# A change to a kernel

A Trainium2 kernel in raw Bass. Each change is traced through the code before it is run; then its result is given, and at the end why.

## The inputs

From the reference program:

~~~python
kernel_name = 'mk_macaron_d2_jaxref_r8_340bd6'
~~~

The reference program's inputs, by name, type and shape:

~~~text
L0_attn_x: float32 [2, 512, 256]
L0_attn_W_in: float32 [1024, 256]
L0_attn_conv_w: float32 [512, 4]
L0_attn_conv_b: float32 [512]
L0_attn_W_x: float32 [160, 512]
L0_attn_W_dt: float32 [512, 128]
L0_attn_b_dt: float32 [512]
L0_attn_A_log: float32 [512, 16]
L0_attn_Dp: float32 [512]
L0_attn_W_out: float32 [256, 512]
L0_ffn_W1: float32 [1024, 256]
L0_ffn_W2: float32 [256, 1024]
L0_ffn_W3: float32 [1024, 256]
L1_attn_Wq: float32 [256, 256]
L1_attn_bq: float32 [256]
L1_attn_Wk: float32 [256, 256]
L1_attn_bk: float32 [256]
L1_attn_Wv: float32 [256, 256]
L1_attn_bv: float32 [256]
L1_attn_Wo: float32 [256, 256]
L1_attn_bo: float32 [256]
L1_ffn_gate_w: float32 [8, 256]
L1_ffn_w1: float32 [8, 256, 176]
L1_ffn_w2: float32 [8, 176, 256]
L1_ffn_w3: float32 [8, 256, 176]
L1_ffn_sw1: float32 [256, 176]
L1_ffn_sw2: float32 [176, 256]
L1_ffn_sw3: float32 [256, 176]
~~~

## The kernel

This version passes the check below. Parts that the changes do not touch are left out, as marked.

~~~python
import concourse.bass as bass
from concourse import mybir
from contextlib import ExitStack
import numpy as np
F32 = mybir.dt.float32
BF16 = mybir.dt.bfloat16
F32R = mybir.dt.float32r
ALU = mybir.AluOpType
ACT = mybir.ActivationFunctionType
AX = mybir.AxisListType
P = 128
NB, T, D = 2, 512, 256
TC, DC = T // P, D // P
FH = 1024
FM = FH // P
DI, DS, DTR, DCONV = 512, 16, 128, 4
EC = DI // P
NE, EH = 8, 176
RC = NE * EH // P
MH = (NE + 1) * EH
MM = -(-MH // P)
LAST_ROWS = MH - (MM - 1) * P
MOE_ORDER = list(range(RC, MM)) + list(range(RC))
NH, HD = 16, 16
SLOTS = 6
Q_RUNS = ((0, 3), (1, 2), (2, 1))
# ... lines 27 to 30 left out
TILE_AT = [0, 512, 1024, 512 + TILE_COLS[1]]
PT_COLS = sum(TILE_COLS)
# ... lines 33 to 36 left out
HEAD = 4
HALVES = 2
HH = NH // HALVES
# ... lines 40 to 42 left out
FFN0, MAMBA, FFN1, MOE0, ATTN, MOE1 = range(6)
# ... lines 44 to 51 left out
CF = {"ident": (0, 128), "hadamard": (128, 256), "lower": (256, 320)}
# ... lines 53 to 56 left out
def build(nc, x, W_in, conv_w, conv_b, W_x, W_dt, b_dt, A_log, Dp, W_out, W1, W2, W3, Wq, bq, Wk, bk,
          Wv, bv, Wo, bo, gate_w, w1, w2, w3, sw1, sw2, sw3, const_f, const_b, aux_q, aux_k, out):
    ctx = ExitStack()
    with ctx:
# ... lines 61 to 67 left out
        xnT_hi, xnT_lo = xnT[:, 0:NB * DC * T], xnT[:, NB * DC * T:]
# ... lines 69 to 74 left out
        sigT = sb("sigT", T)
# ... lines 76 to 78 left out
        with nc.sbuf_tensor("shared", [P, SHARED], F32) as shared:
# ... lines 80 to 89 left out
        def bank(i, n=1):
            return PS[:, i * 512:(i + n) * 512]
        def cut(region, at, n, dt=F32):
# ... lines 93 to 100 left out
        ident, hadamard, lower = (const_of(cf, CF, n) for n in ("ident", "hadamard", "lower"))
# ... lines 102 to 155 left out
        q32, a = cut(shared, a, DC * T)
        k32, a = cut(shared, a, DC * T)
# ... lines 158 to 176 left out
        ld = {n: sem("ld_" + n) for n in ("x", "const", "W1", "W3", "W2", "Win", "Wx", "Wdt", "Wout", "attn",
# ... lines 178 to 184 left out
        xnT_high, xnT_ev = sem("xnT_high"), sem("xnT_ev")
        down_done, resid_done = sem("down_done"), sem("resid_done")
        dve_chain = sem("dve_chain")
        stored = sem("stored")
        def stage_sems(stage, names):
            return {n: sem(f"s{stage}_{n}") for n in names}
        S = {}
        for st in (FFN0, FFN1):
            S[st] = stage_sems(st, ("up", "silu", "prod", "high", "hid", "used"))
        for st in (MOE0, MOE1):
            S[st] = stage_sems(st, ("up", "silu", "prod", "high", "hid", "used", "score", "sig", "sigt", "comb", "combt",
                                    "combT", "cb", "mixed"))
        S[MAMBA] = stage_sems(MAMBA, ("xp", "z", "ini", "tap", "xc", "zs", "dt", "dtT", "bc", "stack", "dl", "abs",
                                      "e", "ln", "u", "sp", "dx", "dx_p", "col0", "B", "C", "cev", "dA", "mul",
                                      "scan", "hc", "ys", "yf"))
        TAPS = sorted(((c, DCONV - 2 - i) for c in range(EC) for i in range(DCONV - 1)),
                      key=lambda ct: (2 * ct[0] + (DCONV - 2 - ct[1]) * 1.5, ct[0]))
# ... lines 202 to 208 stand in the diff
        REST = {n: i + 1 for i, n in enumerate(("q32", "k_1", "q_1", "k_2", "q_2"))}
        def cast_at(b, c, name):
            return b * (DC * len(CAST)) + (c * len(CAST) + CAST[name])
        def rest_at(b, c, name):
            return b * (DC * len(REST)) + (c * len(REST) + REST[name])
        HEADED = {"DVE": [resid_done, S[MAMBA]["mul"], S[MAMBA]["scan"], S[ATTN]["max"], S[ATTN]["otok"]]
                  + [S[st][n] for st in (FFN0, FFN1, MOE0, MOE1) for n in ("hid", "prod")],
                  "ACT": [S[MAMBA]["cev"], S[ATTN]["p"], S[ATTN]["o4"]], "POOL": [S[MAMBA]["hc"]],
                  "PE": [S[MAMBA]["ys"], S[ATTN]["av"], S[ATTN]["ot"]]
                  + [S[st]["used"] for st in (FFN0, FFN1, MOE0, MOE1)]}
# ... lines 219 to 228 left out
        def add_softplus(eng, c, link, wait_for_log):
            pos, low = sp_pos[c], sp_low[c]
            dt_, x_, o = (t[:, c * T:(c + 1) * T] for t in (delta, xc, dx))
# ... lines 232 to 236 left out
        class TensorProgram:
            def __init__(self, pe):
                self.pe = pe
            def prepare(self):
                pe, n, low = self.pe, 0, []
                pe.wait_ge(ld["const"], 32)
                for name, groups in PREP:
                    pe.wait_ge(ld[PREP_LOAD[name]], PREP_COUNT[name])
# ... lines 245 to 256 left out
                for g in range(FM // 2):
# ... lines 258 to 260 left out
                    for j in range(2):
                        for k in range(DC):
                            src = w2_mix[:, k * FH + (2 * g + j) * P:k * FH + (2 * g + j + 1) * P]
                            last = nc.tensor.transpose(bank(5 + g % 2)[:, (2 * j + k) * P:(2 * j + k + 1) * P], src,
                                                       ident[:, :])
# ... lines 266 to 269 left out
                    pe.wait_ge(w2_ev, g + 1)
                    nc.tensor.matmul(bank(g), hadamard, w2_raw2[:, g * 512:(g + 1) * 512],
                                     start=True, stop=True).then_inc(had_up, 1)
            def product(self, o, lhs, rhs, start, stop):
# ... lines 274 to 285 stand in the diff
                for ch in range(DC):
                    self.norm_transpose(k, ch)
            def input_product(self, o, w, at, rows, stride, b):
                for k in range(DC):
                    cols_ = slice(k * stride + at, k * stride + at + rows)
                    x_ = bass.ds(b * DC * T + k * T, T)
                    last = self.product(o, (w[0][:, cols_], w[1][:, cols_]), (xnT_hi[:, x_], xnT_lo[:, x_]),
                                        k == 0, k == DC - 1)
                return last
            def down(self, it, chunks, bias=False):
                pe = self.pe
                pe.wait_ge(resid_done, HEAD + it)
                for tc in range(TC):
                    o = bank(5 + tc // 2)[:, (tc % 2) * D:(tc % 2 + 1) * D]
                    for i, (rows, lhs, rhs) in enumerate(chunks):
                        last = nc.tensor.matmul(o, lhs[0:rows, tc * P:(tc + 1) * P], rhs[0:rows, :],
                                                start=(i == 0), stop=(i == len(chunks) - 1 and not bias))
                    if bias:
                        last = nc.tensor.matmul(o, ones_row[0:1, :], bo_row[0:1, :], start=False, stop=True)
                last.then_inc(down_done, 1)
# ... lines 306 to 309 left out
            def down_chunk(self, s, b, count, p, rows, w2, at):
# ... lines 311 to 318 left out
                last.then_inc(s["used"] if p < count - 1 else down_done, 1)
            def ffn(self, st, b):
# ... lines 321 to 323 left out
                pe.wait_ge(xnT_ev, 2 * it + 2)
                self.open_output(it)
                for m in range(FM + 2):
# ... lines 327 to 330 left out
                    else:
                        self.norm_transpose(it + 2, m - FM)
                    if m >= 2:
                        self.down_chunk(s, b, FM, m - 2, P, W2T, (m - 2) * D)
            def moe(self, st, b):
                pe, s, it = self.pe, S[st], 2 * st + b
                split = 0 if st == MOE0 else MM
                pe.wait_ge(xnT_ev, 2 * it + 2)
# ... lines 339 to 344 stand in the diff
                        rows = LAST_ROWS if m == MM - 1 else P
                        if p != 1:
                            pe.wait_ge(s["prod"], HEAD + b * MM + max(p - 1, 0))
                        pe.wait_ge(moe_split, split + p + 1)
                        self.input_product(bank(p % 2)[0:rows, :], w1h, m * P, rows, MH, b)
                        self.input_product(bank(2 + p % 2)[0:rows, :], w3h, m * P, rows, MH, b)\
# ... lines 351 to 372 stand in the diff
                    if p >= 2:
                        d = MOE_ORDER[p - 2]
                        self.down_chunk(s, b, MM, p - 2, LAST_ROWS if d == MM - 1 else P, (w2_hi, w2_lo), d * D)
            def mamba(self, b):
                pe, s, it = self.pe, S[MAMBA], 2 * MAMBA + b
                def project(o, w, stride, at, width):
                    for k in range(EC):
                        last = nc.tensor.matmul(o[0:width, :], w[:, k * stride + at:k * stride + at + width],
# ... lines 381 to 385 left out
                pe.wait_ge(xnT_ev, 2 * it + 2)
# ... lines 387 to 416 left out
                pe.wait_ge(s["stack"], b + 1)
                broadcast_b(0, 0, 0)
                pe.wait_ge(s["abs"], (b + 1) * EC)
                for half in range(2):
                    if half:
                        pe.wait_ge(xnT_ev, 2 * it + 4)
                    for j in range(2):
                        nc.tensor.matmul(bank(SUM_BANKS[half][j]), ident_b[:, :], zero_b[:, :], start=True, stop=False)
                    def quad(q, first=False, final=False):
# ... lines 426 to 457 left out
                last.then_inc(down_done, 1)
            def attention(self, b):
                pe, s, it = self.pe, S[ATTN], 2 * ATTN + b
                pe.wait_ge(xnT_ev, 2 * it + 2)
                for n, (w, c) in enumerate(((WqT, 0), (WkT, 0), (WqT, 1), (WkT, 1), (WvT, 0), (WvT, 1))):
                    if n == 5:
# ... lines 464 to 482 stand in the diff
                                o = bank(2 * qc + j)
                                nc.tensor.matmul(o[:, 0:n], q_stack[0:MAX_ROW, bass.ds((g * 2 + j) * T + qc * P, P)],
                                                 k_stack[0:MAX_ROW, bass.ds((g * 2 + j) * T, n)],
                                                 start=True, stop=False)
                                last = nc.tensor.matmul(o[:, n - P:n], ident_b[:, :], mask_q[:, :],
                                                        start=False, stop=True)
                            last.then_inc(s["s1"], 1)
                def maxima_to_rows(half):
                    pe.wait_ge(s["mparts"], b * HALVES + half + 1)
                    w = 3 * HH * TC
# ... lines 493 to 505 stand in the diff
                    if j == 0:
                        pe.wait_ge(s["mrows"], (b + 1) * HALVES)
                        for half in range(HALVES if hq is not FIRST else 1):
                            pe.wait_ge(s[f"mstacked{half}"], (b + 1) * 16)
                    for kc in range(TC):
                        n = TILE_COLS[kc]
                        o = bank(3 * (j % 2), 3)[:, TILE_AT[kc]:TILE_AT[kc] + n]
                        keys = k_stack[0:STACK, bass.ds((hq * 4 + j) * T + kc * P, P)]
                        nc.tensor.matmul(o, keys, q_stack[0:STACK, bass.ds((hq * 4 + j) * T + kc * P, n)],
                                         start=True, stop=False)
                        last = nc.tensor.matmul(o[:, 0:P], ident_b[:, :], mask_k[:, :], start=False, stop=True)
                    last.then_inc(s["s2"], 1)
                def values(hq, j):
                    pe.wait_ge(s["p"], HEAD + b * NH + hq * 4 + (j + 1))
# ... lines 520 to 522 left out
                    for kc in range(TC):
                        n = TILE_COLS[kc]
                        at = (j % 2) * PT_COLS + TILE_AT[kc]
# ... lines 526 to 536 left out
                def group(hq, first=False, final=False):
# ... lines 538 to 540 left out
                    if not first:
# ... lines 542 to 547 left out
                    values(hq, 3)
                FIRST, groups = 0, NH // 4
                scores(FIRST, 0)
                group(FIRST, first=True)
# ... lines 552 to 557 stand in the diff
                    for tc in range(TC):
                        last = nc.tensor.transpose(bank(c)[:, tc * P:(tc + 1) * P],
                                                   o_tok[:, tc * D + c * P:tc * D + (c + 1) * P], ident[:, :])
                    last.then_inc(s["oT_up"], 1)
                pe.wait_ge(s["oT"], b * DC + DC)
                self.down(it, [(P, oT[:, c * T:(c + 1) * T], WoT[:, c * D:(c + 1) * D]) for c in range(DC)], bias=True)
        class ScalarProgram:
            def __init__(self, act):
                self.act = act
            def prepare(self):
                act, n = self.act, 0
                nc.scalar.preload_act_table(ACT.Sqrt)
                self.norm_sd(1)
                for name, groups in PREP:
                    for group, dst in zip(groups, PREP_DST[name]):
                        act.wait_ge(prep_tr, n + 1)
                        o, src = evacuation(n, dst)
                        nc.scalar.activation(o, src, ACT.Copy).then_inc(prep_ev, 1)
                        n += 1
                self.norm_evacuate(1, 0)
                for g in range(FM // 2):
                    act.wait_ge(w2_up, g + 1)
                    nc.scalar.activation(w2_raw2[:, g * 512:(g + 1) * 512], bank(5 + g % 2), ACT.Copy)\
                        .then_inc(w2_ev, 1)
                for g in range(FM // 2):
                    act.wait_ge(had_up, g + 1)
                    nc.scalar.activation(W2T[0][:, g * 512:(g + 1) * 512], bank(g), ACT.Copy).then_inc(had_hi, 1)
                act.wait_ge(ld["cols"], 16 * COL_LOADS)
# ... lines 586 to 595 stand in the diff
                self.act.wait_ge(var_ready, k)
                nc.scalar.activation(stats[:, 36:40], stats[:, 32:36], ACT.Sqrt).then_inc(sd_ready, 1)
            def gate(self, s, b, count, p, rows=P):
                act, slot = self.act, p % 2
                act.wait_ge(s["up"], b * count + p + 1)
                act.wait_ge(s["hid"], HEAD + b * count + max(p - 1, 0))
                nc.scalar.activation(gated[0:rows, slot * T:(slot + 1) * T], bank(slot)[0:rows, :], ACT.Silu)\
                    .then_inc(s["silu"], 1)
            def high(self, s, b, count, p, rows=P):
# ... lines 605 to 607 left out
                nc.scalar.activation(ring[p % RING][0][0:rows, :], gated[0:rows, slot * T:(slot + 1) * T], ACT.Copy)\
                    .then_inc(s["high"], 1)
            def ffn(self, st, b):
                act, s, it = self.act, S[st], 2 * st + b
                self.norm_sd(it + 2)
                nc.scalar.preload_act_table(ACT.Silu)
# ... lines 614 to 616 left out
                        self.gate(s, b, FM, p)
                    self.high(s, b, FM, p - 1)
                self.norm_evacuate(it + 2, 1 - b)
            def moe(self, st, b):
# ... lines 621 to 628 stand in the diff
                nc.scalar.preload_act_table(ACT.Silu)
                self.gate(s, b, MM, 0, rows(0))
                self.gate(s, b, MM, 1, rows(1))
                self.high(s, b, MM, 0, rows(0))
                for p in range(2, MM + 1):
                    if p == 2:
# ... lines 635 to 640 stand in the diff
                if st == MOE0 or b == 0:
                    self.norm_evacuate(it + 2, 1 - b)
            def mamba(self, b):
                act, s, it = self.act, S[MAMBA], 2 * MAMBA + b
                act.wait_ge(col_ready, 1)
                nc.scalar.preload_act_table(ACT.Silu)
                def chunk(t, c):
                    return t[:, c * T:(c + 1) * T]
                for c in range(EC + 2):
# ... lines 650 to 653 left out
                    if c >= 2:
                        act.wait_ge(s["tap"], tap_at(b, c - 2, 0))
                        nc.scalar.activation(chunk(xc, c - 2), chunk(xc, c - 2), ACT.Silu).then_inc(s["xc"], 1)
                for c in range(EC):
                    act.wait_ge(s["z"], b * EC + c + 1)
                    nc.scalar.activation(chunk(zs, c), bank(EC + c), ACT.Silu).then_inc(s["zs"], 1)
# ... lines 660 to 662 left out
                nc.scalar.activation(dtT, bank(0), ACT.Copy).then_inc(s["dtT"], 1)
# ... lines 664 to 684 left out
                def step(half, n, u):
                    at = (b * 2 + half) * DS + n
                    act.wait_ge(s["scan"], HEAD + at - 1)
# ... lines 688 to 693 left out
                    act.wait_ge(s["C"], at + 1)
                    act.wait_ge(s["hc"], HEAD + at - 1)
# ... lines 696 to 704 left out
            def attention(self, b):
# ... lines 706 to 708 left out
                def cast(c, name, dst, src, needs):
                    act.wait_ge(s["rest"], rest_at(b, c, needs))
                    nc.scalar.activation(dst, src, ACT.Copy).then_inc(s["cast"], 1)
                def keys(c):
                    act.wait_ge(s["qkv"], b * 6 + 2 * c + 2)
                    nc.scalar.activation(chunk(k32, c), bank(2 * c + 1), ACT.Identity, bias=c_bk[:, c:c + 1])\
                        .then_inc(s["cast"], 1)
                def split(c):
                    k, q = chunk(k32, c), chunk(q32, c)
                    act.wait_ge(s["cast"], cast_at(b, c, "k32"))
                    nc.scalar.activation(part_of(k_parts, c, 0), k, ACT.Copy).then_inc(s["cast"], 1)
                    cast(c, "q_hi", part_of(q_parts, c, 0), q, "q32")
                    cast(c, "k_mid", part_of(k_parts, c, 1), k, "k_1")
                    cast(c, "q_mid", part_of(q_parts, c, 1), q, "q_1")
                    cast(c, "k_lo", part_of(k_parts, c, 2), k, "k_2")
                    cast(c, "q_lo", part_of(q_parts, c, 2), q, "q_2")
                keys(0)
                split(0)
                keys(1)
                self.norm_sd(it + 2)
                for c in range(DC):
                    act.wait_ge(s["qkv"], b * 6 + 5 + c)
# ... lines 731 to 737 stand in the diff
                        .then_inc(s["vtok"], 1)
                split(1)
                nc.scalar.preload_act_table(ACT.Exp)
                for half in range(HALVES):
                    act.wait_ge(s["mt"], b * HALVES + half + 1)
                    nc.scalar.activation(m_rows[0:3 * HH * TC, half * P:(half + 1) * P],
                                         bank(0).bitcast(BF16)[0:3 * HH * TC, 0:P], ACT.Copy).then_inc(s["mrows"], 1)
                def exponential(hq, j):
                    act.wait_ge(s["s2"], b * NH + hq * 4 + (j + 1))
                    act.wait_ge(s["av"], HEAD + b * NH + hq * 4 + (j - 1))
                    nc.scalar.activation(pT[:, (j % 2) * PT_COLS:(j % 2 + 1) * PT_COLS],
                                         bank(3 * (j % 2), 3)[:, 0:PT_COLS], ACT.Exp).then_inc(s["p"], 1)
                def group(hq, final=False):
# ... lines 751 to 754 left out
                    act.wait_ge(s["av"], HEAD + b * NH + hq * 4 + 4)
                    act.wait_ge(s["ot"], HEAD + b * 4 + hq)
                    nc.scalar.activation(o_four, bank(6), ACT.Copy).then_inc(s["o4"], 1)
                exponential(0, 0)
# ... lines 759 to 764 stand in the diff
        class VectorProgram:
            def __init__(self, dve):
                self.dve = dve
                self.base = 0
# ... lines 769 to 782 left out
            def prepare(self):
                dve, n = self.dve, 0
                dve.wait_ge(ld["x"], 16)
# ... lines 786 to 793 left out
                dve.wait_ge(ld["W2"], 16)
                src, dst = w2_raw, w2_mix
                for i, h in enumerate((1, 2, 4)):
# ... lines 797 to 802 left out
                    src, dst = dst, src
                self.norm_low(1, 0)
                for g in range(FM // 2):
                    dve.wait_ge(had_hi, g + 1)
                    w = slice(g * 512, (g + 1) * 512)
                    nc.vector.tensor_tensor(W2T[1][:, w], bank(g), W2T[0][:, w], ALU.subtract).then_inc(had_ev, 1)
# ... lines 809 to 811 left out
            def norm(self, b, k):
                dve = self.dve
                rows = [x_tok[:, bass.ds((b * TC + tc) * D, D)] for tc in range(TC)]
                nc.vector.memset(stats[:, 44:45], 0.0)
                for tc in range(TC):
                    last = nc.vector.bn_stats(stats[:, tc * 6:(tc + 1) * 6], rows[tc])
                self.link(last)
                nc.vector.memset(stats[:, 44:45], 0.0)
                for tc in range(TC):
                    last = nc.vector.bn_aggr(stats[:, 24 + 2 * tc:26 + 2 * tc], stats[:, tc * 6:(tc + 1) * 6])
                self.link(last)
                var = stats[:, 24:32].rearrange("p (t s) -> p t s", s=2)[:, :, 1]
                nc.vector.tensor_scalar_add(stats[:, 32:36], var, EPS).then_inc(var_ready, 1)
                dve.wait_ge(sd_ready, k)
                self.link(nc.vector.reciprocal(stats[:, 40:44], stats[:, 36:40]))
                dve.wait_ge(xnT_tr, 2 * (k - 1))
                for tc in range(TC):
                    last = nc.vector.tensor_scalar(xn_tok[:, tc * D:(tc + 1) * D], rows[tc],
# ... lines 830 to 840 stand in the diff
                for h in range(2):
                    r = x_tok[:, bass.ds((b * TC + 2 * h) * D, 2 * D)]
                    last = nc.vector.scalar_tensor_tensor(r, bank(5 + h), scale, r, ALU.mult, ALU.add)
                last.then_inc(resid_done, 1)
# ... lines 845 to 850 left out
            def low(self, s, b, count, p, rows=P):
# ... lines 852 to 854 left out
                nc.vector.tensor_tensor(lo[0:rows, :], gated[0:rows, slot * T:(slot + 1) * T], hi[0:rows, :],
                                        ALU.subtract).then_inc(s["hid"], 1)
            def ffn(self, st, b):
                s, it = S[st], 2 * st + b
                self.norm(1 - b, it + 2)
# ... lines 860 to 863 left out
                        self.low(s, b, FM, p - 1)
                self.norm_low(it + 2, 1 - b)
                self.residual(it, b, 0.5)
            def moe(self, st, b):
# ... lines 868 to 880 stand in the diff
                        dve.wait_ge(s["cb"], b * RC + p - 1)
                        g = gated[:, (p % 2) * T:(p % 2 + 1) * T]
                        nc.vector.tensor_tensor(g, g, bank(4), ALU.mult).then_inc(s["prod"], 1)
                    self.low(s, b, MM, p - 1, rows(p - 1))
                if st == MOE0 or b == 0:
                    self.norm_low(it + 2, 1 - b)
                self.residual(it, b, 0.5)
            def route_weights(self, s, b):
                dve, v = self.dve, nc.vector
                n = TC * NE
                score, weight = route[:, 0:n], route[:, n:2 * n]
                rank, rest = route[:, 2 * n:3 * n], route[:, 3 * n:4 * n]
                total = route[:, 4 * n:4 * n + TC]
                above = route[:, 256:256 + n * NE]
                equal = route[:, 512:512 + n * NE]
                def grid(t):
                    return t.rearrange("p (t e f) -> p t e f", t=TC, e=NE)
                s3 = score.rearrange("p (t e) -> p t e", t=TC)
                other = s3.unsqueeze(2).broadcast_to([P, TC, NE, NE])
                own = s3.unsqueeze(3).broadcast_to([P, TC, NE, NE])
                dve.wait_ge(s["sigt"], b + 1)
                self.link(v.tensor_scalar_add(score, bank(7)[:, 0:n], 1.0))
                self.link(v.reciprocal(score, score))
                self.link(v.tensor_tensor(grid(above), other, own, ALU.is_gt))
                self.link(v.tensor_tensor(grid(equal), other, own, ALU.is_equal))
                eq = equal.rearrange("p (t f) -> p t f", t=TC)
                self.link(v.tensor_tensor(eq, eq, lower.unsqueeze(1).broadcast_to([P, TC, NE * NE]), ALU.mult))
                self.link(v.tensor_tensor(above, above, equal, ALU.add))
                self.link(v.reduce_sum(rank, above.rearrange("p (a f) -> p a f", f=NE), AX.X))
                self.link(v.scalar_tensor_tensor(weight, rank, 1.5, score, ALU.is_lt, ALU.mult))
                w3d = weight.rearrange("p (t e) -> p t e", t=TC)
                self.link(v.reduce_sum(total, w3d, AX.X))
                self.link(v.tensor_scalar_add(total, total, 1e-20))
                self.link(v.reciprocal(total, total))
                self.link(v.tensor_scalar(total, total, 2.5, None, ALU.mult))
                self.link(v.tensor_tensor(w3d, w3d, total.unsqueeze(2).broadcast_to([P, TC, NE]), ALU.mult))
                parts = route[:, COMB_AT:COMB_AT + n * 3 // 2].bitcast(BF16).rearrange("p (t i e) -> p t i e", t=TC, i=3)
                r3 = rest.rearrange("p (t e) -> p t e", t=TC)
                self.link(v.tensor_copy(parts[:, :, 0, :], w3d))
                self.link(v.tensor_tensor(r3, w3d, parts[:, :, 0, :], ALU.subtract))
                self.link(v.tensor_copy(parts[:, :, 1, :], r3))
                self.link(v.tensor_tensor(r3, r3, parts[:, :, 1, :], ALU.subtract))
                v.tensor_copy(parts[:, :, 2, :], r3).then_inc(s["comb"], 1)
            def mamba(self, b):
# ... lines 925 to 957 left out
                v.tensor_copy(bc_stack[64:96, :], bc_rest[64:96, :]).then_inc(s["stack"], 1)
                self.norm_low(it + 2, 1 - b, (0,))
                dve.wait_ge(s["dx"], (b + 1) * 2)
                def times_b(half, n, u):
                    at = (b * 2 + half) * DS + n
                    dve.wait_ge(s["B"], at + 1)
                    dve.wait_ge(s["scan"], HEAD + at - 3)
# ... lines 965 to 968 left out
                def scan(half, n, u):
                    at = (b * 2 + half) * DS + n
                    dve.wait_ge(s["dA"], at + 1)
                    dve.wait_ge(s["mul"], HEAD + at + 1)
                    dve.wait_ge(s["hc"], HEAD + at - 1)
# ... lines 974 to 1006 left out
            def attention(self, b):
                dve, v, s, it = self.dve, nc.vector, S[ATTN], 2 * ATTN + b
                v4 = v_four.rearrange("p (k j e) -> p k j e", k=TC, j=4)
                def rest(c, x, parts, part, needs):
                    dve.wait_ge(s["cast"], cast_at(b, c, needs))
                    x = x[:, c * T:(c + 1) * T]
                    v.tensor_tensor(x, x, part_of(parts, c, part), ALU.subtract).then_inc(s["rest"], 1)
                def queries(c):
                    dve.wait_ge(s["qkv"], b * 6 + 2 * c + 1)
                    v.tensor_scalar(q32[:, c * T:(c + 1) * T], bank(2 * c), c_bq[:, c:c + 1], HD ** -0.5,
                                    ALU.add, ALU.mult).then_inc(s["rest"], 1)
                queries(0)
                for c in range(DC):
                    rest(c, k32, k_parts, 0, "k_hi")
                    rest(c, q32, q_parts, 0, "q_hi")
                    rest(c, k32, k_parts, 1, "k_mid")
                    rest(c, q32, q_parts, 1, "q_mid")
# ... lines 1024 to 1030 stand in the diff
                    with dve.Fori(first, end) as g:
                        for qc in range(TC):
                            n = (qc + 1) * P
                            dve.wait_ge(s["s1"], b * 32 + g * 4 + qc + 1)
                            v.reduce_max(m_all.rearrange("p (h c) -> p h c", c=TC)[:, bass.ds(g * 2, 2), qc],
                                         bank(2 * qc, 2).rearrange("p (j t) -> p j t", j=2)[:, :, 0:n], AX.X)\
                                .then_inc(s["max"], 1)
                for half in range(HALVES):
                    maxima(half * HH // 2, (half + 1) * HH // 2)
                    n = HH * TC
# ... lines 1041 to 1047 left out
                    v.tensor_copy(parts[2], rest_of_m).then_inc(s["mparts"], 1)
                def load_values(hq):
                    dve.wait_ge(s["vtok"], b * DC + DC)
                    dve.wait_ge(s["av"], HEAD + b * NH + hq * 4)
                    v.tensor_copy(v4[:, :, :, 0:HD],
                                  v_tok.rearrange("p (k f) -> p k f", k=TC)[:, :, bass.ds(hq * 4 * HD, 4 * HD)]
                                  .rearrange("p k (j e) -> p k j e", j=4)).then_inc(s["v4"], 1)
                def divide(hq):
                    dve.wait_ge(s["ot"], HEAD + b * 4 + hq + 1)
                    o = bank(7).rearrange("p (a e) -> p a e", e=32)
                    v.reciprocal(recip, o[:, :, HD]).then_inc(s["rc"], 1)
                    dve.wait_ge(s["rc"], b * 4 + hq + 1)
                    v.tensor_tensor(o_tok.rearrange("p (t f) -> p t f", t=TC)[:, :, bass.ds(hq * 4 * HD, 4 * HD)]
                                    .rearrange("p t (j e) -> p t j e", j=4),
                                    bank(7).rearrange("p (t j e) -> p t j e", t=TC, j=4)[:, :, :, 0:HD],
                                    recip.rearrange("p (t j) -> p t j", t=TC).unsqueeze(3)
                                    .broadcast_to([P, TC, 4, HD]), ALU.mult).then_inc(s["otok"], 1)
                load_values(0)
                with dve.Fori(0, NH // 4 - 1) as hq:
# ... lines 1067 to 1072 stand in the diff
            for k in range(width // P):
                for r in range(rows // P):
                    flat.append(src[:, r * width + k * P:r * width + (k + 1) * P])
            for g in range(0, len(flat), 4):
# ... lines 1077 to 1097 left out
        def evacuation(n, dst):
            _, d, kind, _ = dst
            src = bank(n % 4)
            if kind == "three":
                src = src[:, 0:EC * 32].rearrange("p (k c) -> p k c", k=EC).unsqueeze(2).broadcast_to([P, EC, 3, 32])
            elif kind:
                src = src[:, 0:kind]
# ... lines 1105 to 1107 left out
        def _(sp):
# ... lines 1109 to 1112 left out
            sp.dma_start(x_tok[:, :].rearrange("p (n d) -> p n d", d=D), x.rearrange("b (t p) d -> p (b t) d", p=P))\
                .then_inc(ld["x"], 16)
            sp.dma_start(cf[:, :], const_f).then_inc(ld["const"], 16)
            sp.dma_start(grid(raw["W1"], FM), rows_of(W1)).then_inc(ld["W1"], 16)
            sp.dma_start(grid(raw["W3"], FM), rows_of(W3)).then_inc(ld["W3"], 16)
            sp.dma_start(grid(w2_raw, DC), rows_of(W2)).then_inc(ld["W2"], 16)
            sp.dma_start(grid(raw["Win"], FM), rows_of(W_in)).then_inc(ld["Win"], 16)
            sp.dma_start(raw["Wx"], W_x[0:DTR, :]).then_inc(ld["Wx"], 16)
            sp.dma_start(raw["Wxb"][0:32, :], W_x[DTR:DTR + 2 * DS, :]).then_inc(ld["Wx"], 16)
            sp.dma_start(grid(raw["Wdt"], EC), rows_of(W_dt)).then_inc(ld["Wdt"], 16)
            sp.dma_start(grid(raw["Wout"], DC), rows_of(W_out)).then_inc(ld["Wout"], 16)
            for name, w in (("Wq", Wq), ("Wk", Wk), ("Wv", Wv), ("Wo", Wo)):
                sp.dma_start(grid(raw[name], DC), rows_of(w)).then_inc(ld["attn"], 16)
            sp.wait_ge(down_done, 2 * MAMBA + 2)
            for dst, w, sw in ((w1s, w1, sw1), (w3s, w3, sw3)):
                for k in range(DC):
                    v = dst[:, k * MH:(k + 1) * MH]
                    sp.dma_start(v[:, 0:NE * EH].rearrange("p (e h) -> p e h", e=NE),
                                 w[:, k * P:(k + 1) * P, :].rearrange("e p h -> p e h")).then_inc(ld["moe"], 16)
                sp.dma_start(dst[:, :].rearrange("p (k h) -> p k h", k=DC)[:, :, NE * EH:MH],
                             sw.rearrange("(k p) h -> p k h", p=P)).then_inc(ld["moe"], 16)
            sp.dma_start(w2s[:, 0:RC * D].rearrange("p (m d) -> p m d", m=RC),
                         w2.rearrange("e h d -> (e h) d").rearrange("(m p) d -> p m d", p=P)).then_inc(ld["moe"], 16)
            sp.dma_start(w2s[:, RC * D:(RC + 1) * D], sw2[0:P, :]).then_inc(ld["moe"], 16)
            sp.dma_start(w2s[0:LAST_ROWS, (RC + 1) * D:MM * D], sw2[P:EH, :]).then_inc(ld["moe"], 16)
            sp.wait_ge(down_done, 2 * MOE0 + 2)
            sp.dma_start(k_stack[POS_ROW:STACK, :], aux_k).then_inc(ld["aux"], 16)
            sp.dma_start(q_stack[POS_ROW:MAX_ROW, :], aux_q).then_inc(ld["aux"], 16)
            def attention_moves(b):
# ... lines 1142 to 1168 stand in the diff
                        .then_inc(s[f"mwrote{half}"], 16)
                    sp.wait_ge(s[f"mwrote{half}"], (b + 1) * 16)
                    sp.dma_start(q_stack[MAX_ROW:STACK, half * HH * T:(half + 1) * HH * T],
                                 scratch_m[half].rearrange("(i a) q -> i (a q)", i=3)).then_inc(s[f"mstacked{half}"], 16)
# ... lines 1173 to 1180 left out
        def _(pool):
            def mamba(b):
# ... lines 1183 to 1192 left out
                with pool.Fori(0, 2 * DS // 4) as q:
                    for u in range(4):
                        at = b * 2 * DS + q * 4 + u
                        pool.wait_ge(s["scan"], HEAD + at + 1)
                        pool.wait_ge(s["cev"], HEAD + at + 1)
                        pool.wait_ge(s["ys"], HEAD + at - 3)
# ... lines 1199 to 1225 left out
            pool.wait_ge(ld["moe"], 16 * MOE_LOADS)
            pool.wait_ge(down_done, 2 * FFN1 + 2)
            split_moe_weights(0)
            s = S[ATTN]
            pool.wait_ge(s["s2"], NB * NH)
            pool.wait_ge(s["av"], HEAD + NB * NH)
# ... lines 1232 to 1234 left out
        def _(act):
            act.dma_start(cb[:, :], const_b).then_inc(ld["const"], 16)
            act.dma_start(raw["gate"][0:NE, :], gate_w).then_inc(ld["gate"], 16)
            act.dma_start(bo_row[0:1, :], bo.rearrange("(a n) -> a n", a=1)).then_inc(ld["bo"], 16)
            at = 0
            for v in (conv_b, b_dt, Dp, bq, bk, bv):
                n = v.shape[0] // P
                act.dma_start(raw["vec"][at:at + n, :], v.rearrange("(c p) -> c p", p=P)).then_inc(ld["vec"], 16)
                at += n
            act.dma_start(c_convw.rearrange("p (c k) -> p c k", c=EC), conv_w.rearrange("(c p) k -> p c k", p=P))\
                .then_inc(ld["cols"], 16)
            act.dma_start(c_A.rearrange("p (c s) -> p c s", c=EC), A_log.rearrange("(c p) s -> p c s", p=P))\
                .then_inc(ld["cols"], 16)
# ... lines 1248 to 1257 left out
        def _(dve):
# ... lines 1259 to 1269 left out
        def _(pe):
# ... lines 1271 to 1277 left out
            pe.wait_ge(ld["bo"], 16)
# ... lines 1279 to 1286 left out
def _constants():
    def bf16(v):
        return (np.ascontiguousarray(v, dtype=np.float32).view(np.uint32) >> 16).astype(np.uint16)
    def parts(v):
        res, rest = [], np.asarray(v, np.float32)
        for _ in range(3):
            hi = (rest.view(np.uint32) & 0xFFFF0000).view(np.float32)
            res.append(hi)
            rest = (rest - hi).astype(np.float32)
# ... lines 1296 to 1311 left out
        for part in range(3):
# ... lines 1313 to 1319 left out
    for sp in slope:
# ... lines 1321 to 1344 left out
~~~

## The check

Each version is built for the chip and then run in the instruction-level simulator with its race detector on. The run must end, and the outputs must be finite and agree with the reference within bounds. A version can fail by a data race, a semaphore race, a deadlock, NaN or inf, wrong values, a read of memory that it has not written, or a refusal by the build. The simulator fills memory that was never written with NaN and refuses most reads of bytes that still belong to an earlier tile. The race detector takes semaphore waits and drains, with what follows from them, as order. Queue order serves between TensorE's matmuls and transposes, except in the row-tile case below; on another engine it does not order a compute instruction's write after an earlier compute instruction's read, whatever the distance. It also counts as data races, when nothing orders them, two engines on one PSUM bank and 32-partition quadrant, reads included; two matmuls from different row tiles of one tiling mode into one bank and quadrant; and two Pool instructions in which different Q7 cores both read or both write the same 16 partitions, the cores being counted from each operand's start partition. A wait on an engine's compute instruction covers its earlier compute instructions. Most reads of SBUF or PSUM bytes last written under another tensor's name are refused, padding included.

## Change 1, to the kernel above

~~~diff
--- before.py
+++ after.py
@@ -202,7 +202,7 @@
         def tap_at(b, c, tap):
             return b * len(TAPS) + (TAPS.index((c, tap)) + 1)
         S[ATTN] = stage_sems(ATTN, ("qkv", "cast", "rest", "v_ev", "vt", "vtok", "wroteq0", "wroteq1", "wrotek0",
-                                    "wrotek1", "stacked0", "stacked1", "s1", "max", "mparts", "mt", "mrows", "mwrote0",
+                                    "wrotek1", "stacked0", "stacked1", "stacked2", "stacked3", "s1", "max", "mparts", "mt", "mrows", "mwrote0",
                                     "mwrote1", "mstacked0", "mstacked1", "s2", "p", "v4", "av", "o4", "ot", "otok",
                                     "oT_up", "oT", "rc"))
         CAST = {n: i + 1 for i, n in enumerate(("k32", "k_hi", "q_hi", "k_mid", "q_mid", "k_lo", "q_lo"))}
@@ -274,12 +274,13 @@
                 for i, (l, r) in enumerate(((1, 0), (0, 1), (0, 0))):
                     last = nc.tensor.matmul(o, lhs[l], rhs[r], start=(start and i == 0), stop=(stop and i == 2))
                 return last
-            def norm_transpose(self, k, ch):
+            def norm_transpose(self, k, ch, at=7):
                 pe = self.pe
                 pe.wait_ge(xn_done, k)
-                pe.wait_ge(xnT_ev, 2 * (k - 1) + ch)
+                if at == 7:
+                    pe.wait_ge(xnT_ev, 2 * (k - 1) + ch)
                 for tc in range(TC):
-                    last = nc.tensor.transpose(bank(7)[:, tc * P:(tc + 1) * P],
+                    last = nc.tensor.transpose(bank(at)[:, tc * P:(tc + 1) * P],
                                                xn_tok[:, tc * D + ch * P:tc * D + (ch + 1) * P], ident[:, :])
                 last.then_inc(xnT_tr, 1)
             def norm_transposes(self, k):
@@ -339,6 +340,11 @@
                 self.input_product(bank(7)[0:NE, :], (gateT[:, 0:DC * NE], gateT[:, DC * NE:]), 0, NE, NE, b)\
                     .then_inc(s["score"], 1)
                 self.open_output(it)
+                pe.wait_ge(s["sig"], b + 1)
+                for tc in range(TC):
+                    last = nc.tensor.matmul(bank(7)[:, tc * NE:(tc + 1) * NE], sigT[0:NE, tc * P:(tc + 1) * P],
+                                            ident[0:NE, 0:NE], start=True, stop=True)
+                last.then_inc(s["sigt"], 1)
                 for p in range(MM + 2):
                     if p < MM:
                         m = MOE_ORDER[p]
@@ -351,22 +357,15 @@
                             .then_inc(s["up"], 1)
                     elif st == MOE0 or b == 0:
                         self.norm_transpose(it + 2, p - MM)
-                    if p == 0:
-                        pe.wait_ge(s["sig"], b + 1)
-                        for tc in range(TC):
-                            last = nc.tensor.matmul(bank(7)[:, tc * NE:(tc + 1) * NE],
-                                                    sigT[0:NE, tc * P:(tc + 1) * P], ident[0:NE, 0:NE],
-                                                    start=True, stop=True)
-                        last.then_inc(s["sigt"], 1)
-                    if p == 2:
+                    if p == 1:
                         pe.wait_ge(s["comb"], b + 1)
                         parts = route[:, COMB_AT:COMB_AT + TC * 3 * NE // 2].bitcast(BF16)
                         for tc in range(TC):
                             last = nc.tensor.transpose(bank(7)[0:3 * NE, :].bitcast(BF16)[:, tc * P:(tc + 1) * P],
                                                        parts[:, tc * 3 * NE:(tc + 1) * 3 * NE], ident_b[:, :])
                         last.then_inc(s["combt"], 1)
+                    if 2 <= p < MM:
                         pe.wait_ge(s["combT"], b + 1)
-                    if 2 <= p < MM:
                         pe.wait_ge(s["prod"], HEAD + b * MM + p)
                         nc.tensor.matmul(bank(4), expert_b[0:3 * NE, m * P:(m + 1) * P], combT[0:3 * NE, :],
                                          start=True, stop=True).then_inc(s["cb"], 1)
@@ -464,19 +463,18 @@
                         pe.wait_ge(resid_done, HEAD + it)
                     self.input_product(bank(n), w, c * P, P, D, b).then_inc(s["qkv"], 1)
                 for c in range(DC):
-                    self.norm_transpose(it + 2, c)
                     pe.wait_ge(s["v_ev"], b * DC + c + 1)
                     for tc in range(TC):
                         last = nc.tensor.transpose(bank(6 - 2 * c)[:, tc * P:(tc + 1) * P],
                                                    v32[:, c * T + tc * P:c * T + (tc + 1) * P], ident[:, :])
                     last.then_inc(s["vt"], 1)
-                def scores_by_query(first, end, half, before):
+                def scores_by_query(first, end, quad, before):
                     with pe.Fori(first, end) as g:
                         for qc in range(TC):
                             n = (qc + 1) * P
                             pe.wait_ge(s["max"], HEAD + b * 32 + g * 4 + qc - 3)
                             if qc == 0:
-                                pe.wait_ge(s[f"stacked{half}"], (b + 1) * 16 * 6)
+                                pe.wait_ge(s[f"stacked{quad}"], (b + 1) * 16 * 6)
                                 for sm, count in before:
                                     pe.wait_ge(sm, count)
                             for j in range(2):
@@ -493,13 +491,14 @@
                     nc.tensor.transpose(bank(0).bitcast(BF16)[0:w, 0:P], m_parts[:, half * w:(half + 1) * w],
                                         ident_b[:, :]).then_inc(s["mt"], 1)
                 pairs = NH // 2
-                scores_by_query(0, pairs // 2, 0, ((ld["aux"], 16 * 2), (s["rest"], rest_at(b, 1, "q32")),
-                                                   (s["cast"], cast_at(b, 1, "k32")), (s["vtok"], (b + 1) * DC),
-                                                   (xnT_ev, 2 * it + 4)))
-                scores_by_query(pairs // 2, pairs // 2 + 1, 1, ())
+                scores_by_query(0, 2, 0, ((ld["aux"], 16 * 2), (s["rest"], rest_at(b, 1, "q32")),
+                                          (s["cast"], cast_at(b, 1, "k32")), (s["vtok"], (b + 1) * DC)))
+                scores_by_query(2, 4, 1, ())
+                scores_by_query(4, 5, 2, ())
                 pe.wait_ge(s["max"], HEAD + (b * 32 + (pairs // 2) * 4 + 1))
                 maxima_to_rows(0)
-                scores_by_query(pairs // 2 + 1, pairs, 1, ((s["mrows"], b * HALVES + 1),))
+                scores_by_query(5, 6, 2, ((s["mrows"], b * HALVES + 1),))
+                scores_by_query(6, pairs, 3, ())
                 maxima_to_rows(1)
                 def scores(hq, j):
                     pe.wait_ge(s["p"], HEAD + b * NH + hq * 4 + (j - 1))
@@ -552,6 +551,9 @@
                 with pe.Fori(1, groups - 1) as hq:
                     group(hq)
                 group(groups - 1, final=True)
+                pe.wait_ge(s["p"], HEAD + (b + 1) * NH)
+                for ch in range(DC):
+                    self.norm_transpose(it + 2, ch, at=2 + ch)
                 outputs_to_tokens(groups - 1)
                 pe.wait_ge(s["otok"], HEAD + b * 4 + 4)
                 for c in range(DC):
@@ -586,10 +588,10 @@
                 nc.scalar.activation(c_A, c_A, ACT.Exp).then_inc(a_ready, 1)
                 act.wait_ge(a_ready, 1)
                 nc.scalar.mul(c_A, c_A, -1.0).then_inc(a_ready, 1)
-            def norm_evacuate(self, k, target, chunks=range(DC)):
+            def norm_evacuate(self, k, target, chunks=range(DC), banks=(7, 7)):
                 for ch in chunks:
                     self.act.wait_ge(xnT_tr, 2 * (k - 1) + ch + 1)
-                    nc.scalar.activation(xnT_hi[:, bass.ds(target * DC * T + ch * T, T)], bank(7), ACT.Copy)\
+                    nc.scalar.activation(xnT_hi[:, bass.ds(target * DC * T + ch * T, T)], bank(banks[ch]), ACT.Copy)\
                         .then_inc(xnT_high, 1)
             def norm_sd(self, k):
                 nc.scalar.preload_act_table(ACT.Sqrt)
@@ -621,8 +623,6 @@
                 act, s, it = self.act, S[st], 2 * st + b
                 def rows(p):
                     return LAST_ROWS if MOE_ORDER[p] == MM - 1 else P
-                if st == MOE0 or b == 0:
-                    self.norm_sd(it + 2)
                 nc.scalar.preload_act_table(ACT.Exp)
                 act.wait_ge(s["score"], b + 1)
                 nc.scalar.activation(sigT[0:NE, :], bank(7)[0:NE, :], ACT.Exp, scale=-1.0).then_inc(s["sig"], 1)
@@ -635,6 +635,9 @@
                         act.wait_ge(s["combt"], b + 1)
                         nc.scalar.activation(combT[0:3 * NE, :], bank(7)[0:3 * NE, :].bitcast(BF16)[:, 0:T], ACT.Copy)\
                             .then_inc(s["combT"], 1)
+                    if p == MM // 2 and (st == MOE0 or b == 0):
+                        self.norm_sd(it + 2)
+                        nc.scalar.preload_act_table(ACT.Silu)
                     if p < MM:
                         self.gate(s, b, MM, p)
                     self.high(s, b, MM, p - 1, rows(p - 1))
@@ -731,7 +734,6 @@
                     nc.scalar.activation(chunk(v32, c), bank(4 + c), ACT.Identity, bias=c_bv[:, c:c + 1])\
                         .then_inc(s["v_ev"], 1)
                 for c in range(DC):
-                    self.norm_evacuate(it + 2, 1 - b, (c,))
                     act.wait_ge(s["vt"], b * DC + c + 1)
                     nc.scalar.activation(v_tok.rearrange("p (t d) -> p t d", t=TC)[:, :, c * P:(c + 1) * P],
                                          bank(6 - 2 * c).rearrange("p (t d) -> p t d", t=TC), ACT.Copy)\
@@ -759,6 +761,7 @@
                 with act.Fori(0, NH // 4 - 1) as hq:
                     group(hq)
                 group(NH // 4 - 1, final=True)
+                self.norm_evacuate(it + 2, 1 - b, banks=(2, 3))
                 for c in range(DC):
                     act.wait_ge(s["oT_up"], b * DC + c + 1)
                     nc.scalar.activation(oT[:, c * T:(c + 1) * T], bank(c), ACT.Copy).then_inc(s["oT"], 1)
@@ -830,11 +833,12 @@
                                                    stats[:, 24 + 2 * tc:25 + 2 * tc], stats[:, 40 + tc:41 + tc],
                                                    ALU.subtract, ALU.mult)
                 last.then_inc(xn_done, 1)
-            def norm_low(self, k, target, chunks=range(DC)):
+            def norm_low(self, k, target, chunks=range(DC), banks=(7, 7)):
                 for ch in chunks:
                     self.dve.wait_ge(xnT_high, 2 * (k - 1) + ch + 1)
                     x_ = bass.ds(target * DC * T + ch * T, T)
-                    nc.vector.tensor_tensor(xnT_lo[:, x_], bank(7), xnT_hi[:, x_], ALU.subtract).then_inc(xnT_ev, 1)
+                    nc.vector.tensor_tensor(xnT_lo[:, x_], bank(banks[ch]), xnT_hi[:, x_], ALU.subtract)\
+                        .then_inc(xnT_ev, 1)
             def residual(self, it, b, scale):
                 dve = self.dve
                 dve.wait_ge(down_done, it + 1)
@@ -868,13 +872,13 @@
                 dve, s, it = self.dve, S[st], 2 * st + b
                 def rows(p):
                     return LAST_ROWS if MOE_ORDER[p] == MM - 1 else P
-                if st == MOE0 or b == 0:
-                    self.norm(1 - b, it + 2)
+                self.route_weights(s, b)
                 self.times_gate(s, b, MM, 0, rows(0)).then_inc(s["prod"], 1)
-                self.route_weights(s, b)
                 self.low(s, b, MM, 0, rows(0))
                 self.times_gate(s, b, MM, 1, rows(1)).then_inc(s["prod"], 1)
                 for p in range(2, MM + 1):
+                    if p == MM // 2 and (st == MOE0 or b == 0):
+                        self.norm(1 - b, it + 2)
                     if p < MM:
                         self.times_gate(s, b, MM, p).then_inc(s["mixed"], 1)
                         dve.wait_ge(s["mixed"], b * RC + p - 1)
@@ -1024,7 +1028,6 @@
                     if c == 0:
                         queries(1)
                         self.norm(1 - b, it + 2)
-                        self.norm_low(it + 2, 1 - b)
                 self.link(v.memset(v_four, 0.0))
                 v.memset(v4[:, :, :, HD:HD + 1], 1.0)
                 def maxima(first, end):
@@ -1067,6 +1070,7 @@
                     load_values(hq + 1)
                     divide(hq)
                 divide(NH // 4 - 1)
+                self.norm_low(it + 2, 1 - b, banks=(2, 3))
                 self.residual(it, b, 1.0)
         def blocks(src, rows, width):
             out_, flat = [], []
@@ -1142,27 +1146,30 @@
                 s = S[ATTN]
                 sources = (("k", k_parts, scratch_k, k_stack), ("q", q_parts, scratch_q, q_stack))
                 for c in range(DC):
-                    heads = slice(c * HH * T, (c + 1) * HH * T)
-                    sp.wait_ge(s[f"stacked{c}"], b * 16 * 6)
+                    for quad in (2 * c, 2 * c + 1):
+                        sp.wait_ge(s[f"stacked{quad}"], b * 16 * 6)
                     for i, part in enumerate(("hi", "mid", "lo")):
                         for n, parts, scratch, _ in sources:
                             sp.wait_ge(s["cast"], cast_at(b, c, f"{n}_{part}"))
                             sp.dma_start(scratch[c, i].rearrange("d h t -> h d t"), part_of(parts, c, i))\
                                 .then_inc(s[f"wrote{n}{c}"], 16)
-                    for n, _, scratch, stack in sources:
-                        sp.wait_ge(s[f"wrote{n}{c}"], (b + 1) * 16 * 3)
-                        sp.wait_ge(s["s2"], b * NH)
-                        sp.wait_ge(down_done, 2 * ATTN + b)
-                        row = 0
-                        for part, slots in Q_RUNS:
-                            to = stack[row:row + slots * HD, heads]
-                            if n == "k":
-                                src = scratch[c, 0:slots].rearrange("i d h t -> (i d) (h t)")
-                            else:
-                                src = scratch[c, part:part + 1].rearrange("i d h t -> i d (h t)")\
-                                    .broadcast_to([slots, HD, HH * T])
-                            sp.dma_start(to, src).then_inc(s[f"stacked{c}"], 16)
-                            row += slots * HD
+                    for quad in range(2):
+                        heads = slice((2 * c + quad) * 4 * T, (2 * c + quad + 1) * 4 * T)
+                        own = slice(quad * 4, (quad + 1) * 4)
+                        for n, _, scratch, stack in sources:
+                            sp.wait_ge(s[f"wrote{n}{c}"], (b + 1) * 16 * 3)
+                            sp.wait_ge(s["s2"], b * NH)
+                            sp.wait_ge(down_done, 2 * ATTN + b)
+                            row = 0
+                            for part, slots in Q_RUNS:
+                                if n == "k":
+                                    src = scratch[c, 0:slots, :, own].rearrange("i d h t -> (i d) (h t)")
+                                else:
+                                    src = scratch[c, part:part + 1, :, own].rearrange("i d h t -> i d (h t)")\
+                                        .broadcast_to([slots, HD, 4 * T])
+                                sp.dma_start(stack[row:row + slots * HD, heads], src)\
+                                    .then_inc(s[f"stacked{2 * c + quad}"], 16)
+                                row += slots * HD
                 for half in range(HALVES):
                     sp.wait_ge(s["mrows"], b * HALVES + half + 1)
                     sp.dma_start(scratch_m[half], m_rows[0:3 * HH * TC, half * P:(half + 1) * P])\
~~~

### Trace

1. Hunks in order.
- Semaphores `stacked2`, `stacked3` are added to S[ATTN].
- `norm_transpose` gains `at`; the `xnT_ev` wait is kept only for bank 7.
- PE `moe`: the `sigt` matmuls (bank 7) move before the p loop, the `comb` transposes move to p == 1, and the `combT` wait applies for 2 <= p < MM.
- PE `attention`: the early norm transposes go; score loops are cut by quad; the `xnT_ev` entry of `before` goes; norm transposes go into banks 2 and 3 after the last group.
- ACT and DVE: `norm_evacuate` and `norm_low` take `banks`. In `moe`, `norm_sd` and `norm` move to p == 6 and `route_weights` becomes first. In `attention`, both evacuations move to the end.
- SP: stack loads are split into quads of 4 heads.

2. Constants: RC = 11, MH = 1584, MM = 13, LAST_ROWS = 48, MOE_ORDER = 11, 12, 0..10, MM // 2 = 6. The named stage semaphores total 12 + 28 + 28 + 33 = 101. With the visible others, the count stays below the 256 on the core, of which some are reserved.

3. Bank 7 in `moe`, b = 0. PE writes scores and increments `score`; ACT reads bank 7 and increments `sig`; PE waits `sig`, then overwrites bank 7 and increments `sigt`. DVE reads it in the first op of `route_weights`, and `comb` covers that read. PE waits `comb` at p = 1 before the transposes, and ACT reads after `combt`. PE waits `combT` at p = 2, and norm transposes reach bank 7 only at p = 13. The chain has no gap.

4. Can PE stop at p = 1 on `comb`? DVE needs only `sigt` to finish `route_weights`, and that is issued before the loop. The `up` increment for p = 1 precedes the wait, so ACT runs gates 0 and 1. Then `high(0)` needs `prod` 1, which DVE gives after routing. PE at p = 2 needs `combT`; ACT gives it at its p = 2 after `high(0)`. No cycle.

5. Trip p = 6. ACT waits `var_ready` k before gate 6. DVE reaches `norm` after `low(4)`, which needs `high(4)`, done in ACT trip 5. DVE trip 5 also needs `cb` at 4; PE has issued four at its p = 2..5, the last needing `prod` at HEAD + 5 (p = 0..4). `norm` then waits `sd_ready`, which ACT gives right there. The last trip p = 12 and the transposes at p = 13 and 14 find `xn_done` met. After the Sqrt, `preload_act_table(ACT.Silu)` restores the table for gate 6.

6. Removing `norm_sd` from the top of ACT's `moe` also removes a wait on DVE. Does gate 0 overwrite `gated` while the previous stage's DVE `low` still reads it? `hid >= HEAD` is empty at b = 0. But `up` comes from PE, which waited `xnT_ev, 2 * it + 2`; at MOE0 that is 14, incremented by `norm_low` in FFN1 b = 1, after the last `low`. For MOE1 it is 22, incremented after the last `divide` of attention. The transitive order through PE closes it.

7. Does `norm` see the finished residual? DVE now waits `sigt` beforehand, which PE issues after the `open_output` call. That body is left out, but `norm` only comes later in the same DVE program than it did, so nothing is loosened by the move. `route` reuse at b = 1 follows `sigt`, itself after PE's `comb` wait of b = 0.

8. Attention banks. `scores_by_query` writes banks 0..7. Without `xnT_ev, 2 * it + 4`, who guards bank 7? The early transposes that used it are gone. Earlier readers are the previous `norm_low`, covered by `xnT_ev, 2 * it + 2`, and at b = 1 `divide` of b = 0, covered by PE's `otok` wait. Banks 0..3 are guarded by `rest` and `cast` waits, 4 and 6 by `vtok`, and 5 by `v_ev` at both chunks. Bank 6's residual reader is behind `resid_done` at n == 5.

9. Norm transposes into banks 2 and 3. Score tiles use banks 0..2 for even j and 3..5 for odd j; ACT's exponentials read them. `pe.wait_ge(s["p"], HEAD + (b + 1) * NH)` demands all 16 heads of the batch. ACT waits `xnT_tr` and reads bank 2, then bank 3; DVE reads each only after its `xnT_high`. So ACT on 3 beside DVE on 2 touches different banks. Next writers of 2 and 3 are attention b = 1 (waits `xnT_ev` 20, both chunks of k = 10) and MOE1 (22). No conflict.

10. Ending order. PE: norm transposes, tokens of group 3, `otok` wait, transposes to banks 0 and 1, `oT` wait, `down`. ACT: o4, two evacuations, then `oT`. DVE: `divide(3)`, two `norm_low`, residual. The transposes need only `p` and an early `xn_done`; `divide(3)` needs `ot`, which PE issues next; `oT` follows. Nothing circles. `norm` of the next batch waits `xnT_tr` 2(k-1), met by then.

11. Is `xn_tok` overlaid by an attention buffer? Its life now reaches the end of attention, while its allocation is in lines left out. No printed line shows an overlap with `o_tok` or `pT`; this stays a residual doubt. `xnT` for batch 1 - b is written later than before and read only after `xnT_ev`.

12. Quads. Each `stacked` gets 2 sources x 3 runs x 16 = 96 per batch, matching `(b + 1) * 16 * 6`. Pairs 0-1 read heads 0-3 (quad 0), 2-3 quad 1, 4 and 5 quad 2, and 6-7 quad 3. The columns `(2c + quad) * 4 * T` span 2048, so c = 1, quad = 1 ends at 8192 = 16 heads. The source `scratch[c, 0:slots, :, own]` keeps i and d mergeable (stride HH * T under HD * HH * T), and h, t contiguous at 4 * T. Row counts are 48, 32 and 16.

13. Reuse of scratch at b = 1 waits both quads at 96; each reader of scratch[c] counts into one of them. The stack overwrite waits `s2` and `down_done`. No batch 1 increment of a quad precedes SP's wait on that quad's batch 0 total, and only the full count is awaited. Second-phase scores come after all four quads in PE order.

14. `maxima_to_rows(0)` still sits after pair 4, with `max` at 17 trips past HEAD and `mrows` checked before pair 5. The loop cut at 4-5 and 5-6 preserves that.

15. Weighing: no fault stands. The riskiest access is the bank 2 and 3 transposes, closed by `pe.wait_ge(s["p"], HEAD + (b + 1) * NH)`. The unseen placement of `xn_tok` is the main remaining doubt. The forecast is a pass.

Verdict before the run: it passes the check (chance of passing: 83 in 100).

### Result

The version passed the check.

## Why change 1 passed

A near version deadlocked:

~~~text
DeadlockException: Deadlock detected!
simulate(): machine quiescent with 34 timeline(s) still parked — deadlock:
  core 0 I-1398: parked on SemWait { wait: SyncWait { sync_type: semaphore, id: 129, ant_name: Some("var_ready"), wait_mode: sem_ge_reg, wait_value: None, wait_reg: Some("Activation_tmp_1395") }, receive_overhead_ns: 8 }
  core 0 I-3099: parked on SemWait { wait: SyncWait { sync_type: semaphore, id: 152, ant_name: Some("s3_silu"), wait_mode: sem_ge_reg, wait_value: None, wait_reg: Some("DVE_tmp_3096") }, receive_overhead_ns: 7 }
[cut]
~~~

From that version to this one:

~~~diff
--- before.py
+++ after.py
@@ -878,4 +878,6 @@
                 self.times_gate(s, b, MM, 1, rows(1)).then_inc(s["prod"], 1)
                 for p in range(2, MM + 1):
+                    if p == MM // 2 and (st == MOE0 or b == 0):
+                        self.norm(1 - b, it + 2)
                     if p < MM:
                         self.times_gate(s, b, MM, p).then_inc(s["mixed"], 1)
@@ -885,6 +887,4 @@
                         nc.vector.tensor_tensor(g, g, bank(4), ALU.mult).then_inc(s["prod"], 1)
                     self.low(s, b, MM, p - 1, rows(p - 1))
-                    if p == MM // 2 and (st == MOE0 or b == 0):
-                        self.norm(1 - b, it + 2)
                 if st == MOE0 or b == 0:
                     self.norm_low(it + 2, 1 - b)
~~~

The new midpoint norm in `moe` could most easily have broken. ACT at p = 6 runs `self.norm_sd(it + 2)`, which waits `var_ready`, before `self.gate(s, b, MM, p)`. So gate 6 cannot start until DVE has issued its variance op. The passing DVE code runs `if p == MM // 2 and (st == MOE0 or b == 0):` / `self.norm(1 - b, it + 2)` at the top of trip 6, before `self.times_gate(s, b, MM, p)`. By then it needs only gate 5 and earlier, which ACT issued before trip 6.

The near version put that norm after `self.low(s, b, MM, p - 1, rows(p - 1))`, so `times_gate` 6 came first. The message agrees: I-1398, using an Activation register, is parked on `var_ready`, and I-3099, using a DVE register, on `s3_silu`, where stage 3 is MOE0. ACT waits for DVE's variance and DVE for ACT's gate 6. The exact trip is likely, since the body of `times_gate` is left out and the message gives register values only by name. The rule comes from the code and the message: on two in-order queues, at least one side must issue what the other awaits before its own wait, and here that side is DVE. No chip run of either version is shown.

The trace in hindsight. Step 5 decided it: it places DVE's norm after `low(4)`, with ACT's `norm_sd` before gate 6, and closes the `sd_ready` handshake. It does not spell out that `times_gate` 6 must come later, but its order already has that. The recount agrees: four `cb` increments at PE p = 2..5, and `prod` at HEAD + 5 covers p = 0..4. One detail of step 5 is false: p = 12 is not the last trip, since `for p in range(2, MM + 1):` ends at 13 on ACT and DVE, and 12 is only the last trip with a gate. The verdict does not rest on it. Step 5 leans on the left-out bodies of `low` and `high`, step 7 passes over `open_output`, and step 11 rests on a left-out allocation. The pass settles step 11's doubt for the simulator: an overlap of `xn_tok` that did harm would have shown as a race, a refused read or wrong values.

To carry over. When a two-engine handshake is moved into the middle of a software-pipelined loop, check that on each engine it falls before the first instruction that waits on the other engine's work issued after its own half.
